# A change to a kernel

A Trainium2 kernel in raw Bass. Each change is traced through the code before it is run; then its result is given, and at the end why.

## The inputs

The reference program's inputs, by name, type and shape:

~~~text
x: float32 [8, 112, 256]
ctx_768: float32 [8, 375, 192]
mask_BxS2_bf1: bool [8, 375]
L0_attn_Wq: float32 [256, 512]
L0_attn_Wkv: float32 [256, 1024]
L0_attn_Wout: float32 [512, 256]
L0_attn_lambda_q1: float32 [32]
L0_attn_lambda_k1: float32 [32]
L0_attn_lambda_q2: float32 [32]
L0_attn_lambda_k2: float32 [32]
L0_attn_gamma: float32 [64]
L0_xattn_Wq: float32 [256, 256]
L0_xattn_bq: float32 [256]
L0_xattn_Wk: float32 [192, 256]
L0_xattn_bk: float32 [256]
L0_xattn_Wv: float32 [192, 256]
L0_xattn_bv: float32 [256]
L0_xattn_Wo: float32 [256, 256]
L0_xattn_bo: float32 [256]
L0_ffn_w_up: float32 [8, 1024, 256]
L0_ffn_w_down: float32 [8, 256, 1024]
L0_ffn_b_up: float32 [8, 1024]
L0_ffn_b_down: float32 [8, 256]
L0_ffn_w_router: float32 [8, 256]
L1_attn_Wq: float32 [256, 256]
L1_attn_bq: float32 [256]
L1_attn_Wk: float32 [256, 256]
L1_attn_bk: float32 [256]
L1_attn_Wv: float32 [256, 256]
L1_attn_bv: float32 [256]
L1_attn_Wo: float32 [256, 256]
L1_attn_bo: float32 [256]
L1_xattn_Wq: float32 [256, 256]
L1_xattn_Wk: float32 [192, 256]
L1_xattn_Wv: float32 [192, 256]
L1_xattn_Wo: float32 [256, 256]
L1_ffn_gate_w: float32 [256, 8]
L1_ffn_gate_b: float32 [8]
L1_ffn_w1: float32 [8, 256, 1024]
L1_ffn_b1: float32 [8, 1024]
L1_ffn_w2: float32 [8, 1024, 256]
L1_ffn_b2: float32 [8, 256]
L2_attn_Wq: float32 [256, 256]
L2_attn_bq: float32 [256]
L2_attn_Wk: float32 [256, 256]
L2_attn_bk: float32 [256]
L2_attn_Wv: float32 [256, 256]
L2_attn_bv: float32 [256]
L2_attn_Wo: float32 [256, 256]
L2_attn_bo: float32 [256]
L2_xattn_Wq: float32 [256, 256]
L2_xattn_bq: float32 [256]
L2_xattn_Wk: float32 [192, 256]
L2_xattn_bk: float32 [256]
L2_xattn_Wv: float32 [192, 256]
L2_xattn_bv: float32 [256]
L2_xattn_Wo: float32 [256, 256]
L2_xattn_bo: float32 [256]
L2_xattn_ln_gamma: float32 [256]
L2_xattn_ln_beta: float32 [256]
L2_ffn_rhs: float32 [256, 256]
L3_attn_w_qkv: float32 [768, 256]
L3_attn_w_out: float32 [256, 256]
L3_attn_b_out: float32 [256]
L3_attn_random_features: float32 [64, 16]
L3_xattn_Wq: float32 [256, 256]
L3_xattn_bq: float32 [256]
L3_xattn_Wk: float32 [192, 256]
L3_xattn_bk: float32 [256]
L3_xattn_Wv: float32 [192, 256]
L3_xattn_bv: float32 [256]
L3_xattn_W1: float32 [256, 512]
L3_xattn_b1: float32 [512]
L3_xattn_W2: float32 [512, 256]
L3_xattn_b2: float32 [256]
L3_ffn_w1_w: float32 [1024, 256]
L3_ffn_w1_s: float32 [1024]
L3_ffn_w2_w: float32 [1024, 256]
L3_ffn_w2_s: float32 [1024]
L3_ffn_h1_w: float32 [1024, 1024]
L3_ffn_h1_s: float32 [1024]
L3_ffn_h2_w: float32 [1024, 1024]
L3_ffn_h2_s: float32 [1024]
L3_ffn_w3_w: float32 [256, 1024]
L3_ffn_w3_s: float32 [256]
~~~

## The kernel

This version passes the check below. Parts that the changes do not touch are left out, as marked.

~~~python
import math
from contextlib import ExitStack
import numpy as np
import concourse.bass as bass
from concourse import mybir
F32 = mybir.dt.float32
BF16 = mybir.dt.bfloat16
F32R = mybir.dt.float32r
U32 = mybir.dt.uint32
U8 = mybir.dt.uint8
ALU = mybir.AluOpType
ACT = mybir.ActivationFunctionType
AX_X = mybir.AxisListType.X
B, T, DM = 8, 112, 256
S2, KC, KT = 375, 96, 125
HEADS, GROUPS = 16, 4
EXPERTS, HID, HALF = 8, 1024, 448
# ... lines 18 to 23 left out
MAGIC = float(1.5 * 2 ** 23)
# ... lines 25 to 30 left out
        self.at, n = {}, 0
# ... lines 32 to 37 left out
        self.name, self.clip, self.mask, self.mlp, self.qk_norm = name, clip, mask, mlp, qk_norm
# ... lines 39 to 48 left out
        self.at, n = {}, 0
# ... lines 50 to 59 left out
        self.at, n = {}, 0
# ... lines 61 to 71 left out
        self.at, n = {}, 0
# ... lines 73 to 86 left out
SUBS = [
# ... lines 88 to 103 left out
    _s.index = _i
    _s.base = {u: int(sum(a.per.get(u, 0) * B for a in SUBS[:_i])) for u in UNITS}
ATTNS = [s for s in SUBS if isinstance(s, (Diff, Cross, Linear, Turned))]
# ... lines 107 to 111 left out
RSLOTS, RCOLS = 4, 2048
PIECE = RCOLS // 2
GLU_ITEMS = 11
RING_X, RING_GLU, RING_H1, RING_H2, RING_W3, RING_ALL = 0, 2, 4, 8, 12, 13
ROWS = 128
REGION = 8
PICKS = (2, 1)
TILES = tuple((B * T * k - EXPERTS) // ROWS + EXPERTS for k in PICKS)
REGIONS = REGION * EXPERTS + max(TILES) + 3
CHUNKS = ((0, 4), (4, 6), (6, 8))
UPCOLS = RCOLS + 8
# ... lines 123 to 141 left out
def decoder(nc, ctxT, mask, x, consts, ffn_small, packs, ring_dram, moe_up, moe_dn, out):
    ctx = ExitStack()
    with ctx:
# ... lines 145 to 151 left out
        x_res = sb("x_res", [T, B, DM])
# ... lines 153 to 158 left out
        xln = sb("xln", [T, 2, DM])
# ... lines 160 to 176 left out
        ctxb = sb("ctxb", [KC, 2, 2, S2])
        maskb = sb("maskb", [T, 2, S2], U8)
# ... lines 179 to 183 left out
        with ExitStack() as turn:
# ... lines 185 to 256 left out
            tiles_of = take(1, 3, 12)
            tile_sum = take(1, 3, 8)
# ... lines 259 to 262 left out
        with ExitStack() as turn:
            def shared(name, shape, dt=F32):
                return turn.enter_context(nc.sbuf_tensor(name, shape, dt))
            wup = shared("wup", [128, 3, UPCOLS])
            wdn = shared("wdn", [128, 3, RCOLS])
# ... lines 268 to 273 left out
            acc = take(T, B, DM)
            ygot = take(T, B, 2, DM)
            wtT = take(8, B * T)
# ... lines 277 to 298 left out
        bank = [ctx.enter_context(nc.psum_tensor(f"bank{i}", [128, 512], F32)) for i in range(8)]
# ... lines 300 to 303 left out
        def f(key, rows=128):
            a, n = FFN_AT[key]
            return ffs[0:rows, a:a + n]
        def w(sub, key, rows=128):
# ... lines 308 to 310 left out
        mask_in = [sem("mask_in0"), sem("mask_in1")]
# ... lines 312 to 315 left out
        ctx_in = [sem("ctx_in0"), sem("ctx_in1")]
        out_done = sem("out_done")
        passed = {e.engine: sem(f"passed_{n}") for n, e in (("sp", nc.sync), ("dve", nc.vector), ("pool", nc.gpsimd))}
# ... lines 319 to 331 left out
        xln_ready, xres_done = sem("xln_ready"), sem("xres_done")
        xt_ready, xt_done = sem("xt_ready"), sem("xt_done")
# ... lines 334 to 338 left out
        clear_ready, clear_done = sem("clear_ready"), sem("clear_done")
        ex_ready, route_in = sem("ex_ready"), sem("route_in")
        count_ready, slot_ready, table_ready, xs_ready = sem("count_ready"), sem("slot_ready"), sem("table_ready"), sem("xs_ready")
        sent = sem("sent")
        xrow_in, wup_in, wdn_in = ([sem(f"{k}_in{i}") for i in range(3)] for k in ("xrow", "wup", "wdn"))
        xtile_T, xtile_done = sem("xtile_T"), sem("xtile_done")
        eup_ready, eup_done = sem("eup_ready"), sem("eup_done")
# ... lines 346 to 349 left out
        dn_ready, dn_done = sem("dn_ready"), sem("dn_done")
# ... lines 351 to 358 left out
        cv_ready, cv_done = sem("cv_ready"), sem("cv_done")
# ... lines 360 to 366 left out
        crow_ready, cclip_in = sem("crow_ready"), sem("cclip_in")
# ... lines 368 to 373 left out
        def tile_of(n, i):
            return sum(TILES[:n]) + i
        def at(sub, unit, b, k):
            return START + sub.base[unit] + int(sub.per[unit]) * b + k
        def xt_at(sub, b):
            return START + B + sub.base["row"] + b + 1
# ... lines 380 to 385 left out
        def wait_xres(eng, sub, b):
            if sub.index == 0:
                eng.wait_ge(x_in, 16)
            else:
                eng.wait_ge(xres_done, START + sub.base["row"] + b + 1 - B)
# ... lines 391 to 398 left out
        def apart(eng):
            eng.sem_inc(passed[eng.engine], 1)
        def cross_steps(eng, step, drain, per=4):
            def run(b0, first, last, drained, count):
                for s in range(count):
                    b, g, p = b0 + s // per, s % per, s // per
                    back = [None] * 4
                    for k in range(4):
                        if not (first and s < k) and not (drained and s >= k):
                            back[k] = (b0 + (s - k) // per, (s - k) % per, (s - k) // per % 2)
                    step(b, g, p, back, more=not drained and not (last and p == 1),
                         one=not (first and p == 0) and not (drained and p == 1), two=not first)
# ... lines 411 to 416 left out
        def _(sp):
            sp.dma_start(cst[:, :], consts).then_inc(consts_in, 16)
            sp.dma_start(x_res[:, :, :], x.rearrange("b t d -> t b d")).then_inc(x_in, 16)
            sp.dma_start(wat[0][:, 0:ATTNS[0].cols], packs[0]).then_inc(weights_in[0], 16)
            sp.dma_start(wat[1][:, 0:ATTNS[1].cols], packs[1]).then_inc(weights_in[1], 16)
            sp.dma_start(ffs[:, :], ffn_small).then_inc(ffn_small_in, 16)
            sp.wait_ge(clear_ready, 1)
            for i in range(REGIONS // 8):
                sp.dma_start(slots[8 * i:8 * i + 8, :, :].rearrange("r p d -> (r p d)").rearrange("(p n) -> p n", p=128),
                             mlpw[:, 0, :]).then_inc(clear_done, 16)
            def pieces(sub, first, items):
                sp.wait_ge(cpv_done, at(ATTNS[7], "c4", B - 1, GROUPS))
                for i, item in enumerate(items):
                    for half in range(2):
                        j = first + 2 * i + half
                        sp.wait_ge(w_split, START + j - 1)
                        sp.dma_start(landing[:, half, :], ring_dram[item, :, half * PIECE:(half + 1) * PIECE])\
# ... lines 434 to 440 stand in the diff
                    if i not in at_tile:
                        at_tile[i] = (sp.value_load(table[0:1, 0, i:i + 1], min_val=0, max_val=EXPERTS - 1),
                                      sp.value_load(table[0:1, 1, i:i + 1], min_val=0, max_val=REGIONS - 1))
                    return at_tile[i]
                def up_weights(i):
                    g = tile_of(n, i)
                    if g >= 3:
                        sp.wait_ge(eup_done, g - 2)
                    sp.dma_start(wup[:, g % 3, :], moe_up[n, bass.ds(registers(i)[0], 1), :, :].rearrange("o p n -> (o p) n"))\
                        .then_inc(wup_in[g % 3], 16)
                def down_weights(i):
                    g = tile_of(n, i)
                    if g >= 3:
                        sp.wait_ge(edn_ready, g - 2)
                    sp.dma_start(wdn[:, g % 3, :], moe_dn[n, bass.ds(registers(i)[0], 1), :, :].rearrange("o p n -> (o p) n"))\
                        .then_inc(wdn_in[g % 3], 16)
                def rows_to(i):
                    g = tile_of(n, i)
                    if g >= 3:
                        sp.wait_ge(xtile_T, g - 2)
                    sp.dma_start(xrow[:, g % 3, :], slots[bass.ds(registers(i)[1], 1), :, :].rearrange("o p d -> (o p) d"))\
                        .then_inc(xrow_in[g % 3], 16)
                def store(i):
                    g = tile_of(n, i)
                    sp.wait_ge(edn_done, g + 1)
# ... lines 466 to 478 stand in the diff
                    if i + 3 < count:
                        rows_to(i + 3)
                        up_weights(i + 3)
                    if i:
                        store(i - 1)
# ... lines 484 to 515 stand in the diff
                    nxt = ATTNS[sub.order + 2]
                    sp.dma_start(wat[sub.slot][:, 0:nxt.cols], packs[nxt.order]).then_inc(weights_in[nxt.slot], 16)
            for sub in SUBS:
                if isinstance(sub, Cross):
                    cross_context(sub)
                    nxt = SUBS[sub.index + 1]
                    if nxt.index in (2, 5):
                        expert_tiles(nxt)
                    if nxt.index == 5:
                        for i in range(2):
# ... lines 526 to 532 stand in the diff
            sp.wait_ge(out_done, 16 * B)
        @block.tensor
        def _(pe):
            ident = c("ident")
            for s in (dk_ready, do_ready, dnT_ready, at_ready, arot_ready, as_ready, anm_ready, sp_ready, sv_ready, ln2_ready, lkv_ready, so_ready, xt_ready, up_ready,
                      dn_ready, q_T, cq_ready, ck_ready, cv_ready, cs_ready, ct_ready, cpv_done, con_T, cob_T, chid_ready, cy_ready,
                      ns_ready, nv_done, nq_ready, nk_summed):
                pe.sem_inc(s, START)
            def ctx_wait(sub, b, p):
                pe.wait_ge(ctx_in[p], 64 * sub.ctx_before + 8 * (b - p) + 16)
# ... lines 543 to 545 left out
            def rows_t(sub, b, p, ps=TL):
                pe.wait_ge(xln_ready, at(sub, "row", b, 1))
                pe.wait_ge(xt_done, xt_at(sub, b) - 1)
                for k in range(2):
                    mm = pe.transpose(ps[:, DM + k * T:DM + (k + 1) * T], xln[:, p, 128 * k:128 * k + 128], ident[0:T, 0:T])
                mm.then_inc(xt_ready, 1)
# ... lines 552 to 592 left out
            def stage_before(sub):
                wait_weights(pe, sub)
                before = SUBS[sub.index - 1]
                pe.wait_ge(dn_done, START + before.base["dn"] + int(before.per["dn"] * B))
# ... lines 597 to 1163 left out
            def cross_normed(sub):
# ... lines 1165 to 1192 left out
                def value_rows(b, p, t, out):
# ... lines 1194 to 1196 left out
                    mm.then_inc(cv_ready, 1)
# ... lines 1198 to 1210 left out
                def values(b, p):
                    pe.wait_ge(cot_in, at(sub, "t1", b, 0))
                    pe.wait_ge(v_zero, 2)
                    pe.wait_ge(cv_done, at(sub, "c3", b, 3))
# ... lines 1215 to 1230 left out
                def step(b, t, p, back, more, one, two):
                    if back[0]:
                        scores_t(b, t, p)
                    if t == 0:
                        if more:
                            pe.wait_ge(nk_ready, START + b + 1)
                            query_rows(b + 1, 1 - p)
                            pe.wait_ge(cv_done, at(sub, "c3", b, 0))
# ... lines 1239 to 1248 left out
                    if t == 1:
# ... lines 1250 to 1252 left out
                        if one:
                            if back[0]:
                                pe.wait_ge(cv_done, at(sub, "c3", b, 1))
# ... lines 1256 to 1262 left out
                        if more:
                            if one:
                                pe.wait_ge(con_step, at(sub, "t2", b, 0))
                            pe.wait_ge(cv_done, at(sub, "c3", b, 1))
                            queries_t(b + 1, 1 - p, TL)
                    if t == 2:
# ... lines 1269 to 1272 left out
                        if more:
                            pe.wait_ge(cv_done, at(sub, "c3", b, 2))
# ... lines 1275 to 1282 left out
                        if one:
                            if two:
                                pe.wait_ge(xt_done, xt_at(sub, b - 2))
# ... lines 1286 to 1291 left out
            def experts(sub, router, bias):
                n = sub.index // 3
                route_logits(n, 2, router)
                for _ in range(8 if n else 4):
                    warm(bank[3], 256)
                route_ranks(n, 2)
                for _ in range(0 if n else 10):
                    warm(bank[3], 256)
                pe.wait_ge(count_ready, 7 if n else 4)
                for t in range(B):
                    mm = pe.transpose(bank[1 + t // 4][0:8, t % 4 * T:(t % 4 + 1) * T], wts[:, t, :], ident[0:T, 0:T])
# ... lines 1303 to 1321 stand in the diff
                    pe.wait_ge(wup_in[g % 3], 16 * (g // 3 + 1))
                    if g >= 2:
                        pe.wait_ge(eup_done, g - 1)
                    for m in range(8):
                        for k in range(2):
                            mm = pe.matmul(bank[2 + 2 * (g % 2) + m // 4][:, m % 4 * ROWS:(m % 4 + 1) * ROWS],
                                           wup[:, g % 3, k * HID + 128 * m:k * HID + 128 * m + 128], xtile[:, g % 2, k, :],
# ... lines 1329 to 1331 left out
                def down(i):
                    g = tile_of(n, i)
                    pe.wait_ge(eup_done, g + 1)
                    pe.wait_ge(wdn_in[g % 3], 16 * (g // 3 + 1))
                    if g >= 2:
                        pe.wait_ge(edn_done, g - 1)
                    for k in range(8):
# ... lines 1339 to 1346 stand in the diff
                up(0)
# ... lines 1348 to 1353 stand in the diff
                for t in range(B):
                    if t >= B - 2:
                        for _ in range(3):
                            warm(bank[3], 256)
                    rows_t(sub, t, t % 2, bank[t % 2])
            def quantised(sub):
                pe.wait_ge(xt_done, xt_at(SUBS[sub.index - 1], B - 1))
# ... lines 1361 to 1368 left out
                with pe.Fori(0, B // 2) as pair:
                    b0 = pair * 2
                    for _ in range(4):
                        warm(OT, 256)
                    for p in range(2):
                        pe.wait_ge(q_step, START + 9 * b0 + 17 + p)
                        pe.wait_ge(q_done, START + b0 + p - 1)
# ... lines 1376 to 1379 left out
                    for p in range(2):
                        pe.wait_ge(q_done, START + b0 + p + 1)
                        pe.wait_ge(dn_done, START + sub.base["dn"] + b0 + p - 1)
                        for k in range(2):
                            mm = pe.matmul(bank[4 + p][0:T, 0:DM], qbT[:, p, k, :], rqT[:, k, :], start=(k == 0), stop=(k == 1))
                        mm.then_inc(dn_ready, 1)
# ... lines 1386 to 1389 left out
            def glu(sub):
                ub, db, wb = START + sub.base["up"], START + sub.base["dn"], START
# ... lines 1392 to 1396 left out
                for u in range(2):
# ... lines 1398 to 1429 left out
                    if u == 0:
                        pe.wait_ge(xt_done, xt_at(SUBS[sub.index - 1], B - 1))
                    for t in range(4 * u, 4 * u + 4):
                        pe.wait_ge(dn_done, db + t - 3)
# ... lines 1434 to 1441 left out
                        mm.then_inc(dn_ready, 1)
            pe.wait_ge(x_in, 16)
            pe.wait_ge(consts_in, 16)
            for b in range(B):
# ... lines 1446 to 1449 left out
                mm.then_inc(xt_ready, 1)
# ... lines 1451 to 1466 left out
        def _(act):
# ... lines 1468 to 1471 left out
            def rows_in(sub_row, b, ps=TL):
                act.wait_ge(xt_ready, START + sub_row + b + 1)
# ... lines 1474 to 1480 left out
            def queries_keys(sub, b, p, func):
                act.wait_ge(sp_ready, at(sub, "s1", b, 1))
                for s, key in enumerate(("bq", "bk")):
                    for m in range(2):
                        ins = nc.scalar.activation(a_x[:, p, 2 * s + m, :], bank[4][:, (2 * s + m) * T:(2 * s + m + 1) * T], func,
                                                   bias=w(sub, key)[:, m:m + 1])
# ... lines 1487 to 1512 left out
                def step(b, g, p, back, more, one, two):
                    if more:
                        queries(b + 1, 1 - p)
                    if back[0]:
                        exps(b)
                    if one:
                        output_columns_d(b - 1)
                    if more:
                        keys(b + 1, 1 - p)
                    if two:
                        rows_in(B + sub.base["row"], b - 2, OT)
                    if back[0]:
                        squares(b)
                    if more:
                        value_rows(b + 1, 1 - p)
# ... lines 1528 to 1532 left out
                def step(b, g, p, back, more, one, two):
                    if more:
                        queries_keys(sub, b + 1, 1 - p, ACT.Exp)
                        value_rows(sub, b + 1, 1 - p)
                    if two:
                        rows_in(B + sub.base["row"], b - 2, bank[5])
# ... lines 1539 to 1549 left out
                def step(b, g, p, back, more, one, two):
                    if more:
                        value_rows(sub, b + 1, 1 - p)
                    if back[0]:
                        exps(b)
                    if two:
                        rows_in(B + sub.base["row"], b - 2, bank[5])
                    if more and not isinstance(b, int) or isinstance(b, int) and b + 2 < B:
                        queries_keys(sub, b + 2, p, ACT.Identity)
# ... lines 1559 to 1586 left out
                def step(b, g, p, back, more, one, two):
                    if back[0]:
                        exps(b, (0, 1, 2))
                    if two:
                        rows_in(B + sub.base["row"], b - 2)
                    if back[0]:
                        exps(b, (3,))
                    if more:
                        squares(b + 1)
                    if back[0]:
                        keys_values(b)
                    if more:
                        table_of(ACT.Sqrt)
                        lengths(b + 1)
                        value_rows(sub, b + 1, 1 - p)
                        table_of(ACT.Exp)
# ... lines 1603 to 1607 left out
            def cross(sub):
                def q_in(b, p, src):
                    act.wait_ge(cq_ready, at(sub, "c1", b, 1))
                    for m in range(2):
                        ins = nc.scalar.activation(c_q[:, p, m, :], src[:, m * T:(m + 1) * T], ACT.Identity,
                                                   bias=w(sub, "bq")[:, m:m + 1])
# ... lines 1614 to 1618 left out
                def value_rows(b, p, t):
                    act.wait_ge(v_zero, 2)
                    act.wait_ge(cv_ready, at(sub, "c3", b, t + 1))
# ... lines 1622 to 1635 left out
                def tile(b, g, p, t):
                    act.wait_ge(cpv_done, at(sub, "c4", b, g - 1))
                    act.wait_ge(ct_ready, at(sub, "c12", b, 3 * g + t + 1))
                    nc.scalar.copy(c_pts[:, g % 2, t, :], bank[4 + (3 * g + t) % 2][0:KT, 0:4 * T]).then_inc(ct0_done, 1)
                def hidden(b):
                    act.wait_ge(chid_ready, at(sub, "m1", b, 1))
                    for m in range(4):
                        ins = nc.scalar.activation(c_hT[:, m, :], TL[:, m * T:(m + 1) * T], ACT.Relu,
                                                   bias=w(sub, "b1")[:, m:m + 1])
# ... lines 1645 to 1681 left out
            def cross_normed(sub):
                def queries_in(b, p, src):
                    act.wait_ge(cq_ready, at(sub, "c1", b, 1))
                    nc.scalar.copy(c_q[:, p, :, :], src[:, 0:2 * T].rearrange("p (m n) -> p m n", m=2)).then_inc(cq_done, 1)
# ... lines 1686 to 1689 left out
                def value_rows(b, p, t, src):
                    act.wait_ge(v_zero, 2)
                    act.wait_ge(cv_ready, at(sub, "c3", b, t + 1))
# ... lines 1693 to 1707 left out
                def step(b, t, p, back, more, one, two):
                    if back[0]:
                        exps(b, t, p, (0, 1))
                    if t in (0, 1) and more:
                        keys(b + 1, 1 - p, t, bank[5])
                    if back[0]:
                        exps(b, t, p, (2,))
                        if t < 2:
                            value_rows(b, p, t, (TL, bank[4])[t])
                        exps(b, t, p, (3,))
                    if t == 1 and more:
                        queries_in(b + 1, 1 - p, TL)
                    if t == 2 and back[0]:
                        value_rows(b, p, 2, bank[5])
                    if t == 2 and two:
                        rows_in(B + sub.base["row"], b - 2)
                cross_steps(act, step, 6, per=3)
            def experts(sub, func):
# ... lines 1726 to 1729 left out
                nc.scalar.copy(wtT[:, HALF:2 * HALF], bank[2][0:8, 0:HALF]).then_inc(wt_done, 1)
                for i in range(TILES[n]):
                    g = tile_of(n, i)
                    act.wait_ge(wup_in[g % 3], 16 * (g // 3 + 1))
                    if g >= 2:
                        act.wait_ge(edn_ready, g - 1)
                    for m in range(8):
                        if m % 4 == 0:
                            act.wait_ge(eup_ready, 2 * g + m // 4 + 1)
                        ins = nc.scalar.activation(htile[:, g % 2, m, :],
                                                   bank[2 + 2 * (g % 2) + m // 4][:, m % 4 * ROWS:(m % 4 + 1) * ROWS], func,
                                                   bias=wup[:, g % 3, RCOLS + m:RCOLS + m + 1])
                    ins.then_inc(eup_done, 1)
# ... lines 1743 to 1748 stand in the diff
                nc.scalar.copy(rsb[:, :], bank[1][0:T, 0:DM]).then_inc(rq_done, 1)
                with act.Fori(0, B // 2) as pair:
                    b0 = pair * 2
                    for p in range(2):
                        act.wait_ge(q_T, START + b0 + p + 1)
                        act.wait_ge(dn_ready, START + sub.base["dn"] + b0 + p - 1)
                        nc.scalar.copy(qbT[:, p, :, :], bank[2 + p][:, 0:2 * T].rearrange("p (m n) -> p m n", m=2))\
                            .then_inc(q_done, 1)
                    for p in range(2):
                        rows_in(B + sub.base["row"], b0 + p)
# ... lines 1759 to 1793 left out
        def _(dve):
# ... lines 1795 to 1809 left out
            def rows_out(sub, b, p):
                dve.wait_ge(xt_ready, xt_at(sub, b) - 2)
                dve.wait_ge(xres_done, at(sub, "row", b, -1))
                normed(sub, b, p, int(sub.per["ln"]) - 1, xln[:, p, :]).then_inc(xln_ready, 1)
            def output_in(sub, b, done, count):
                dve.wait_ge(done, count)
# ... lines 1816 to 1827 left out
            def output_columns(sub, b):
                dve.wait_ge(cob_T, at(sub, "t1", b, 1))
                dve.tensor_tensor(c_oT, TL[:, 0:2 * T].rearrange("p (k n) -> p k n", k=2),
                                  w(sub, "bvT").unsqueeze(2).to_broadcast([128, 2, T]), ALU.add).then_inc(cob_done, 1)
# ... lines 1832 to 1836 left out
            def diff(sub):
# ... lines 1838 to 1870 left out
                def scaled(b):
# ... lines 1872 to 1876 left out
                    dve.tensor_tensor(d_on, d_on, d_rms[:, 4, :].unsqueeze(2).to_broadcast([T, 8, 64]), ALU.mult).then_inc(dn_scaled, 1)
# ... lines 1878 to 1881 left out
                def step(b, g, p, back, more, one, two):
                    if two:
                        residual(sub, b - 2, p)
                    if one:
                        mean_squares(b - 1)
                    if back[0]:
                        maxima(b)
                        maxima_in(b)
                    if one:
                        scaled(b - 1)
                    if two:
                        stats(sub, b - 2, p, 0)
                        rows_out(sub, b - 2, p)
                    if back[0]:
                        values_in(b)
# ... lines 1897 to 1908 left out
                def step(b, g, p, back, more, one, two):
                    if two:
                        residual(sub, b - 2, p)
                    if back[0]:
                        masked(b, (0, 1))
                    if two:
                        stats(sub, b - 2, p, 0)
                    if back[0]:
                        masked(b, (2, 3))
                    if two:
                        rows_out(sub, b - 2, p)
                    if one:
                        output_normed(sub, b - 1)
                    if back[0]:
                        output_in(sub, b, so_ready, at(sub, "o1", b, 1))
                    if one:
                        output_columns(sub, b - 1)
# ... lines 1926 to 1955 left out
                def step(b, g, p, back, more, one, two):
                    if two:
                        residual(sub, b - 2, p)
                    if back[0]:
                        maxima(b, (0, 1))
                    if one:
                        output_in(sub, b - 1, so_ready, at(sub, "o1", b, 0))
                    if back[0]:
                        maxima(b, (2, 3))
                    if more:
                        turned_sin(b + 1)
                    if back[0]:
                        maxima_in(b)
                    if one:
                        output_normed(sub, b - 1)
                    if two:
                        stats(sub, b - 2, p, 0)
                    if more:
                        turned(b + 1, 1 - p)
                    if one:
                        output_columns(sub, b - 1)
                    if two:
                        rows_out(sub, b - 2, p)
# ... lines 1979 to 1991 left out
                def step(b, g, p, back, more, one, two):
                    if two:
                        residual(sub, b - 2, p)
                        stats(sub, b - 2, p, 0)
                        rows_out(sub, b - 2, p)
                    if more:
                        queries_keys(b + 1)
                    if back[0]:
                        keys_values(b)
                    if one:
                        output_normed(sub, b - 1)
                    if one:
                        output_columns(sub, b - 1)
                    if back[0]:
                        output_in(sub, b, so_ready, at(sub, "o1", b, 1))
# ... lines 2007 to 2059 left out
            def split(high, low, src, high_done, count, done):
                dve.tensor_copy(high, src).then_inc(high_done, 1)
                dve.wait_ge(high_done, count)
# ... lines 2063 to 2106 left out
            def route_weights(n, rows):
                step = route_step[n]
                g0, g1, g2, g3, g4, g5 = (gw[:, i, rows] for i in range(6))
                if n == 0:
# ... lines 2111 to 2113 left out
                    first, second = g1, g2
                else:
# ... lines 2116 to 2125 left out
                    first, second = g4, g3
# ... lines 2127 to 2144 left out
            def route_slots(n, r):
# ... lines 2146 to 2156 left out
                step(dve.tensor_copy(slot[:, 0:PICKS[n], rows], slot_f[:, 0:PICKS[n], rows]))
                apart(dve)
                dve.sem_inc(slot_ready, 1)
            def route_scaled(sub, t0, t1):
                wait_xres(dve, sub, t1 - 1)
                for t in range(t0, t1):
                    dve.tensor_scalar(xs[:, t, :], x_res[:, t, :], gw[:, 5, t:t + 1], None, ALU.mult).then_inc(xs_ready, 1)
            def route_table(n):
                step, count = route_step[n], TILES[n]
                step(dve.memset(tiles_of[:, :, :], 0.0))
                step(dve.tensor_scalar(tile_sum[:, 0, :], bank[0][0:1, 8 * B:8 * B + 8], 1.0 / ROWS,
                                       (ROWS - 1.0) / ROWS - 0.5 + 1.0 / (4 * ROWS), ALU.mult, ALU.add))
# ... lines 2169 to 2175 stand in the diff
                numbers = c("tile", 1)[:, 0:count]
                step(dve.tensor_tensor(past[:, 0:count, :], tile_sum[:, 2, :].unsqueeze(1).to_broadcast([1, count, 8]),
                                       numbers.unsqueeze(2).to_broadcast([1, count, 8]), ALU.is_le))
                step(dve.reduce_sum(tile_at[:, 0, 0:count], past[:, 0:count, 0:7], AX_X))
                step(dve.tensor_tensor(past_n[:, 0:count, :], past[:, 0:count, :],
                                       tiles_of[:, 0, 4:12].unsqueeze(1).to_broadcast([1, count, 8]), ALU.mult))
                step(dve.reduce_sum(tile_at[:, 1, 0:count], past_n[:, 0:count, 0:7], AX_X))
                step(dve.tensor_tensor(tile_at[:, 2, 0:count], numbers, tile_at[:, 1, 0:count], ALU.subtract))
                step(dve.tensor_copy(table[:, 0, 0:count], tile_at[:, 0, 0:count]))
                step(dve.scalar_tensor_tensor(out=table[:, 1, 0:count], in0=tile_at[:, 0, 0:count], scalar=float(REGION),
                                              in1=tile_at[:, 2, 0:count], op0=ALU.mult, op1=ALU.add))
                apart(dve)
                dve.sem_inc(table_ready, 1)
# ... lines 2189 to 2237 left out
            def cross(sub):
                def row_of(b, p):
                    dve.wait_ge(mask_in[p], 8 * (b - p) + 16)
                    dve.tensor_scalar(c_row[:, p, :], maskb[:, p, :], -BIG, BIG, ALU.mult, ALU.add).then_inc(crow_ready, 1)
                def clipped(b, g, p):
                    for j in range(2):
# ... lines 2244 to 2247 left out
                        dve.tensor_scalar(c_sc[:, g % 2, j, :], bank[j][0:T, 0:S2], -CLAMP, CLAMP, ALU.max, ALU.min).then_inc(cclip_in, 1)
                    dve.wait_ge(cclip_in, 8 * b + 2 * g + 2)
                    dve.tensor_reduce(nm[:, p, 4 * g:4 * g + 2], c_sc[:, g % 2, 0:2, :], AX_X, ALU.min).then_inc(cmax_ready, 2)
                def scores_in(b, g, p, js):
# ... lines 2252 to 2254 left out
                    for j in js:
# ... lines 2256 to 2259 left out
                        if sub.mask:
                            if h == 0:
                                apart(dve)
                                dve.wait_ge(crow_ready, b + 1)
# ... lines 2264 to 2317 left out
            def experts(sub, key):
# ... lines 2319 to 2330 left out
                else:
                    route_below(1, last)
                    route_hot(1, 2)
                    dve.wait_ge(rt_exp, 4)
                    route_weights(1, last)
                    route_counts(1, 2)
                    route_scaled(sub, *CHUNKS[2])
# ... lines 2338 to 2346 stand in the diff
                    dve.wait_ge(xtile_T, g + 1)
                    if g >= 2:
                        dve.wait_ge(eup_ready, 2 * (g - 1))
                    dve.tensor_copy(xtile[:, g % 2, :, :], bank[g % 2][:, 0:2 * ROWS].rearrange("p (k r) -> p k r", k=2))\
                        .then_inc(xtile_done, 1)
                turned_in(0)
                turned_in(1)
# ... lines 2354 to 2359 stand in the diff
                        dve.wait_ge(stored[g % 3], 16 * (g // 3))
                    dve.tensor_copy(yrow[:, g % 3, :], bank[6 + g % 2][:, 0:DM]).then_inc(edn_done, 1)
                mixed = Steps(dve, mix_step, B * sum(PICKS[:n]), 2 * B)
                for t in range(B):
                    dve.wait_ge(got_in[t % 4], 16 * (2 * sum(PICKS[:n]) + PICKS[n] * (t // 4 + 1)))
                    for k in range(PICKS[n]):
                        if n == 0:
                            mixed(dve.scalar_tensor_tensor(out=acc[:, t, :], in0=ygot[:, t, k, :], scalar=gw[:, 1 + k, t:t + 1],
                                                           in1=acc[:, t, :], op0=ALU.mult, op1=ALU.add))
                        else:
                            mixed(dve.tensor_tensor(acc[:, t, :], ygot[:, t, k, :], acc[:, t, :], ALU.add))
                    dve.tensor_tensor(res[:, t % 2, :], acc[:, t, :], x_res[:, t, :], ALU.add).then_inc(ln_dve, 1)
# ... lines 2372 to 2375 left out
            def quantised(sub):
# ... lines 2377 to 2391 left out
                with dve.Fori(0, B // 2) as pair:
                    b0 = pair * 2
# ... lines 2394 to 2411 left out
                    wait_xres(dve, sub, b0 + 1)
                    dve.wait_ge(q_T, START + b0)
                    apart(dve)
                    for k in range(9):
                        for p in range(2):
                            if k:
                                dve.wait_ge(q_step, START + 9 * b0 + 2 * k - 1 + p)
# ... lines 2419 to 2421 left out
                    for p in range(2):
                        b = b0 + p
                        dve.wait_ge(dn_ready, START + sub.base["dn"] + b + 1)
                        dve.scalar_tensor_tensor(out=junk[:, :], in0=bank[4 + p][0:T, 0:DM], scalar=qs[0:T, p, 4:5],
                                                 in1=rsb[:, :], op0=ALU.mult, op1=ALU.mult).then_inc(dn_done, 1)
                        dve.wait_ge(dn_done, START + sub.base["dn"] + b + 1)
# ... lines 2428 to 2431 left out
            def glu(sub):
                ub, db = START + sub.base["up"], START + sub.base["dn"]
# ... lines 2434 to 2436 left out
                dve.wait_ge(cy_ready, at(SUBS[10], "y1", B - 1, 1))
# ... lines 2438 to 2441 left out
                for u in range(2):
                    first = GLU_ITEMS * u
                    for m in range(24):
                        c = 24 * u + m
                        if m == 0 and u:
                            dve.wait_ge(dn_ready, db + 4)
# ... lines 2448 to 2464 left out
                    for b in range(4 * u, 4 * u + 4):
                        p = b % 2
                        wait_xres(dve, sub, b)
                        dve.wait_ge(dn_ready, db + b + 1)
                        if b == 3:
                            item(GLU_ITEMS + 1)
                        dve.tensor_tensor(junk[:, :], bank[4 + b % 4][0:T, 0:DM], f("s3row", T), ALU.mult).then_inc(dn_done, 1)
                        dve.wait_ge(dn_done, db + b + 1)
                        dve.tensor_tensor(res[:, p, :], junk[:, :], x_res[:, b, :], ALU.add).then_inc(ln_dve, 1)
                        stats(sub, b, p, 0)
                        for done in [b - 1] * (b > 4 * u) + [b] * (b == 4 * u + 3):
                            dve.wait_ge(xres_done, at(sub, "row", done, -1))
                            normed(sub, done, done % 2, 0, xln[:, done % 2, :]).then_inc(xln_ready, 1)
# ... lines 2478 to 2504 left out
        def _(pool):
# ... lines 2506 to 2519 left out
            def keep_rows(sub, b, p):
                pool.wait_ge(xln_ready, at(sub, "row", b, 1))
                apart(pool)
                nc.gpsimd.tensor_copy(x_res[:, bass.ds(b, 1), :].rearrange("p o n -> p (o n)"), xln[:, p, :])\
                    .then_inc(xres_done, 1)
# ... lines 2525 to 2549 left out
                def step(b, g, p, back, more, one, two):
                    if one:
                        root(b - 1)
                    if more:
                        rows_for(sub, b + 1, 1 - p)
                    if two:
                        ln_root(sub, b - 2, p, 0)
                        keep_rows(sub, b - 2, p)
                    if back[0]:
                        residual_rows(sub, b, p)
# ... lines 2560 to 2568 left out
                def step(b, g, p, back, more, one, two):
                    if more:
                        rows_for(sub, b + 1, 1 - p)
                    if two:
                        ln_root(sub, b - 2, p, 0)
                    if more:
                        queries(b + 1, 1 - p)
                    if two:
                        keep_rows(sub, b - 2, p)
                    if back[0]:
                        residual_rows(sub, b, p)
# ... lines 2580 to 2595 left out
                def step(b, g, p, back, more, one, two):
                    if more:
                        rows_for(sub, b + 1, 1 - p)
                        turned_cos(b + 1, 1 - p)
                    if two:
                        ln_root(sub, b - 2, p, 0)
                    if more:
                        queries(b + 1, 1 - p)
                    if two:
                        keep_rows(sub, b - 2, p)
                    if back[0]:
                        residual_rows(sub, b, p)
# ... lines 2608 to 2615 left out
                def step(b, g, p, back, more, one, two):
                    if two:
                        ln_root(sub, b - 2, p, 0)
                    if more:
                        rows_for(sub, b + 1, 1 - p)
                    if two:
                        keep_rows(sub, b - 2, p)
                    if back[0]:
                        residual_rows(sub, b, p)
                cross_steps(pool, step, 2, per=1)
            def send_rows(n, t0, t1):
# ... lines 2627 to 2629 left out
                wait_xres(pool, SUBS[3 * n + 2], t1 - 1)
                for t in range(t0, t1):
                    if n:
                        pool.wait_ge(xs_ready, t + 1)
                    for k in range(PICKS[n]):
                        pool.indirect_dma_start(slot_rows, bass.IndirectOffsetOnAxis(slot[:, k, t:t + 1], 0),
                                                xs[:, t, :] if n else x_res[:, t, :], None).then_inc(sent, 16)
# ... lines 2637 to 2653 left out
                def step(b, g, p, back, more, one, two):
                    if g == 1 and more:
                        spread(b + 1, 1 - p)
                    if sub.clip and back[1]:
                        clip(*back[1])
                    if two and g == y_at + 1:
                        ln_root(sub, b - 2, p, 0)
                    if two and g == y_at + 2:
                        keep_rows(sub, b - 2, p)
                    if g == 3 and back[0]:
                        residual_rows(sub, b, p)
                    if sub.index in (1, 4) and isinstance(b, int) and b >= B - 2:
                        s = 4 * (b - B + 2) + g
                        if sub.index == 1 and 4 <= s < 8:
                            send_rows(0, s - 4, s - 3)
                        elif sub.index == 4 and 6 <= s < 8:
                            send_rows(1, 2 * s - 12, 2 * s - 10)
                        elif s == 11:
                            send_rows(sub.index // 3, *CHUNKS[1])
                cross_steps(pool, step, 8 if sub.mlp else 7)
            def cross_normed(sub):
                def rows_for(b, p):
# ... lines 2676 to 2678 left out
                    nc.gpsimd.tensor_copy(xTb[:, p, :, :], xT[:, :, bass.ds(b * T, T)]).then_inc(nx_ready, 1)
# ... lines 2680 to 2707 left out
                def step(b, t, p, back, more, one, two):
                    if t == 0:
                        if more:
                            query_root(b + 1, 1 - p)
                        if two:
                            ln_root(sub, b - 2, p, 0)
                        if more:
                            key_squares(b + 1, 1 - p, 0)
                    if t == 1:
                        if back[0]:
                            residual_rows(b, p)
                        if more:
                            key_squares(b + 1, 1 - p, 1)
                            spread(b + 1, 1 - p)
                        if two:
                            ln_root(sub, b - 2, p, 1)
                    if t == 2:
                        if more:
                            key_root(b + 1, 1 - p)
                        if two:
                            keep_rows(sub, b - 2, p)
                        if more and not isinstance(b, int) or isinstance(b, int) and b + 2 < B:
                            rows_for(b + 2, p)
# ... lines 2731 to 2743 left out
            def routed(sub):
                n = sub.index // 3
                send_rows(n, *CHUNKS[2])
                def fetch(t):
                    for k in range(PICKS[n]):
                        pool.indirect_dma_start(ygot[:, t, k, :], None, slot_rows,
                                                bass.IndirectOffsetOnAxis(slot[:, k, t:t + 1], 0)).then_inc(got_in[t % 4], 16)
                for i in range(3):
                    last = max(tile_of(n, j) for j in range(TILES[n]) if tile_of(n, j) % 3 == i)
                    pool.wait_ge(stored[i], 16 * (last // 3 + 1))
                for t in range(3):
                    fetch(t)
                ln_root(sub, 0, 0, 0)
                for b in range(B):
                    if b + 3 < B:
# ... lines 2759 to 2765 stand in the diff
                elif isinstance(sub, Linear):
                    linear(sub)
                elif isinstance(sub, Turned):
                    (rope if sub.rope else causal)(sub)
                elif isinstance(sub, Cross):
                    (cross_normed if sub.qk_norm else cross)(sub)
                else:
                    feed_forward(sub)
# ... lines 2774 to 2794 left out
        at, n = sub.at[key]
# ... lines 2796 to 2813 left out
def kernel(**inputs):
# ... lines 2815 to 2824 left out
        at, n = CONST_AT[key]
# ... lines 2826 to 2828 left out
        at, n = FFN_AT[key]
# ... lines 2830 to 2842 left out
    def biases(name, head):
        return {"bq": _columns_of(a[name + "_bq"]), "bk": _columns_of(a[name + "_bk"]),
                "bvT": _columns_of(_by_group(a[name + "_bv"], head))}
# ... lines 2846 to 2879 left out
    moe_up, moe_dn = np.zeros((2, EXPERTS, 128, UPCOLS), np.float32), np.zeros((2, EXPERTS, 128, RCOLS), np.float32)
# ... lines 2881 to 2903 left out
~~~

## The check

Each version is built for the chip and then run in the instruction-level simulator with its race detector on. The run must end, and the outputs must be finite and agree with the reference within bounds. A version can fail by a data race, a semaphore race, a deadlock, NaN or inf, wrong values, a read of memory that it has not written, or a refusal by the build. The simulator fills memory that was never written with NaN and refuses most reads of bytes that still belong to an earlier tile.

## Change 1, to the kernel above

~~~diff
--- before.py
+++ after.py
@@ -434,7 +434,6 @@
                             .then_inc(land_in[half], 16)
             def expert_tiles(sub):
                 n = sub.index // 3
-                sp.wait_ge(table_ready, n + 1)
                 count = TILES[n]
                 at_tile = {}
                 def registers(i):
@@ -466,13 +465,20 @@
                     sp.dma_start(slots[bass.ds(registers(i)[1], 1), :, :].rearrange("o p d -> (o p) d"), yrow[:, g % 3, :])\
                         .then_inc(stored[g % 3], 16)
                     del at_tile[i]
-                up_weights(0)
-                down_weights(0)
+                g = tile_of(n, 0)
+                sp.wait_ge(xt_ready, xt_at(SUBS[sub.index - 1], B - 1))
+                sp.dma_start(wdn[:, g % 3, :], moe_dn[n, 0, :, :]).then_inc(wdn_in[g % 3], 16)
+                next_weights(SUBS[sub.index - 1])
+                first_context(SUBS[sub.index + 2])
+                sp.wait_ge(table_ready, n + 1)
+                registers(0)
+                registers(1)
+                sp.wait_ge(sent, 16 * B * sum(PICKS[:n + 1]))
+                rows_to(0)
+                rows_to(1)
                 up_weights(1)
-                sp.wait_ge(sent, 16 * B * sum(PICKS[:n + 1]))
-                for i in range(3):
-                    rows_to(i)
                 down_weights(1)
+                rows_to(2)
                 up_weights(2)
                 down_weights(2)
                 for i in range(count):
@@ -484,32 +490,43 @@
                     if i + 3 < count:
                         down_weights(i + 3)
                 store(count - 1)
+            def load_context(sub, b, p, first):
+                if not first:
+                    sp.wait_ge(cv_ready, at(sub, "c3", b - 2, 3))
+                    apart(sp)
+                elif sub.index > 1:
+                    sp.wait_ge(cv_ready, at(SUBS[sub.index - 3], "c3", B - 1, 3))
+                if sub.mask:
+                    if not first:
+                        sp.wait_ge(crow_ready, b - 1)
+                        apart(sp)
+                    sp.dma_start(maskb[:, p, :], mask[bass.ds(b, 1), :].to_broadcast([T, S2])).then_inc(mask_in[p], 16)
+                sp.dma_start(ctxb[:, p, :, :], ctxT[bass.ds(b, 1), :, :, :].rearrange("o k c n -> (o k) c n"))\
+                    .then_inc(ctx_in[p], 16)
+            def first_context(sub):
+                load_context(sub, 0, 0, True)
+                load_context(sub, 1, 1, True)
             def cross_context(sub):
-                def load(b, p, first):
-                    if not first:
-                        sp.wait_ge(cv_ready, at(sub, "c3", b - 2, 3))
-                        apart(sp)
-                    elif sub.index > 1:
-                        sp.wait_ge(cv_ready, at(SUBS[sub.index - 3], "c3", B - 1, 3))
-                    if sub.mask:
-                        if not first:
-                            sp.wait_ge(crow_ready, b - 1)
-                            apart(sp)
-                        sp.dma_start(maskb[:, p, :], mask[bass.ds(b, 1), :].to_broadcast([T, S2])).then_inc(mask_in[p], 16)
-                    sp.dma_start(ctxb[:, p, :, :], ctxT[bass.ds(b, 1), :, :, :].rearrange("o k c n -> (o k) c n"))\
-                        .then_inc(ctx_in[p], 16)
-                load(0, 0, True)
-                load(1, 1, True)
+                if sub.index in (1, 10):
+                    first_context(sub)
                 next_weights(SUBS[sub.index - 1])
                 if sub.mlp:
                     sp.wait_ge(xt_ready, xt_at(SUBS[sub.index - 1], B - 1))
                     for j in range(4):
                         sp.dma_start(wat[0][:, j * PIECE:(j + 1) * PIECE], ring_dram[RING_GLU + j // 2, :, j % 2 * PIECE:(j % 2 + 1) * PIECE])\
                             .then_inc(first_in, 16)
+                if sub.index in (1, 4):
+                    n = sub.index // 3
+                    g = tile_of(n, 0)
+                    if n == 0:
+                        sp.wait_ge(clear_done, 16 * (REGIONS // 8))
+                    else:
+                        sp.wait_ge(eup_done, g - 2)
+                    sp.dma_start(wup[:, g % 3, :], moe_up[n, 0, :, :]).then_inc(wup_in[g % 3], 16)
                 with sp.Fori(1, B // 2) as pair:
                     b0 = pair * 2
-                    load(b0, 0, False)
-                    load(b0 + 1, 1, False)
+                    load_context(sub, b0, 0, False)
+                    load_context(sub, b0 + 1, 1, False)
             def next_weights(sub):
                 if sub.order + 2 < len(ATTNS):
                     sp.wait_ge(xt_ready, xt_at(sub, B - 1))
@@ -526,7 +543,8 @@
                             sp.dma_start(mlpw[:, i, :], ring_dram[RING_X + i, :, :]).then_inc(mlp_in, 16)
                     if nxt.index == 11:
                         pieces(nxt, 4, (2 * list(range(RING_GLU, RING_ALL)))[2:])
-                    next_weights(sub)
+                    if nxt.index not in (2, 5):
+                        next_weights(sub)
             for b in range(B):
                 sp.wait_ge(xres_done, START + SUBS[11].base["row"] + b + 1)
                 sp.dma_start(out[b, :, :], x_res[:, b, :]).then_inc(out_done, 16)
@@ -1303,19 +1321,21 @@
                 mm.then_inc(wt_T, 1)
                 pe.wait_ge(wt_done, n + 1)
                 db = START + sub.base["dn"]
-                for t in range(B):
-                    pe.wait_ge(dn_done, db + t - 3)
-                    pe.matmul(bank[4 + t % 4][0:T, 0:DM], wtT[:, t * T:(t + 1) * T], f(bias, 8),
-                              start=True, stop=True).then_inc(dn_ready, 1)
                 count = TILES[n]
                 def turned(i):
                     g = tile_of(n, i)
                     pe.wait_ge(xrow_in[g % 3], 16 * (g // 3 + 1))
                     if g >= 2:
                         pe.wait_ge(xtile_done, g - 1)
+                    if 4 <= i < B + 4:
+                        pe.wait_ge(dn_done, db + i - 3)
                     for k in range(2):
                         mm = pe.transpose(bank[g % 2][:, k * ROWS:(k + 1) * ROWS], xrow[:, g % 3, 128 * k:128 * k + 128], ident)
                     mm.then_inc(xtile_T, 1)
+                def biases(t):
+                    g = tile_of(n, t + 2)
+                    pe.matmul(bank[g % 2][0:T, DM:2 * DM], wtT[:, t * T:(t + 1) * T], f(bias, 8),
+                              start=True, stop=True).then_inc(dn_ready, 1)
                 def up(i):
                     g = tile_of(n, i)
                     pe.wait_ge(xtile_done, g + 1)
@@ -1339,8 +1359,7 @@
                         mm = pe.matmul(bank[6 + g % 2][:, 0:DM], htile[:, g % 2, k, :], wdn[:, g % 3, k * DM:(k + 1) * DM],
                                        start=(k == 0), stop=(k == 7))
                     mm.then_inc(edn_ready, 1)
-                pe.wait_ge(dn_done, db + B)
-                for _ in range(8 if n else 0):
+                for _ in range(8):
                     warm(bank[3], 256)
                 turned(0)
                 turned(1)
@@ -1348,6 +1367,8 @@
                 for i in range(count):
                     if i + 2 < count:
                         turned(i + 2)
+                    if i < B:
+                        biases(i)
                     if i + 1 < count:
                         up(i + 1)
                     down(i)
@@ -1743,6 +1764,7 @@
             def new_rows(sub):
                 for b in range(B):
                     rows_in(B + sub.base["row"], b, bank[b % 2])
+                    nc.scalar.copy(x_res[:, b, :], xln[:, b % 2, :]).then_inc(xres_done, 1)
             def quantised(sub):
                 act.wait_ge(rq_T, 1)
                 nc.scalar.copy(rqT[:, :, :], bank[0][:, 0:512].rearrange("p (k n) -> p k n", k=2)).then_inc(rq_done, 1)
@@ -2169,7 +2191,7 @@
                 apart(dve)
                 dve.sem_inc(route_in, 1)
                 step(dve.tensor_scalar(tile_sum[:, 1, :], tile_sum[:, 0, :], MAGIC, None, ALU.add))
-                step(dve.tensor_scalar(tiles_of[:, 0, 4:12], tile_sum[:, 1, :], -MAGIC, None, ALU.add))
+                step(dve.tensor_scalar(tiles_of[:, 0, 4:12], tile_sum[:, 1, :], -MAGIC, 1.0, ALU.add, ALU.max))
                 step(dve.tensor_tensor(tiles_of[:, 1, 4:12], tiles_of[:, 0, 4:12], tiles_of[:, 0, 3:11], ALU.add))
                 step(dve.tensor_tensor(tiles_of[:, 2, 4:12], tiles_of[:, 1, 4:12], tiles_of[:, 1, 2:10], ALU.add))
                 step(dve.tensor_tensor(tile_sum[:, 2, :], tiles_of[:, 2, 4:12], tiles_of[:, 2, 0:8], ALU.add))
@@ -2338,9 +2360,6 @@
                     route_slots(1, 2)
                     route_table(1)
                 db = START + sub.base["dn"]
-                for t in range(B):
-                    dve.wait_ge(dn_ready, db + t + 1)
-                    dve.tensor_copy(acc[:, t, :], bank[4 + t % 4][0:T, 0:DM]).then_inc(dn_done, 1)
                 count = TILES[n]
                 def turned_in(i):
                     g = tile_of(n, i)
@@ -2354,6 +2373,9 @@
                 for i in range(count):
                     if i + 2 < count:
                         turned_in(i + 2)
+                    if i < B:
+                        dve.wait_ge(dn_ready, db + i + 1)
+                        dve.tensor_copy(acc[:, i, :], bank[tile_of(n, i) % 2][0:T, DM:2 * DM]).then_inc(dn_done, 1)
                     g = tile_of(n, i)
                     dve.wait_ge(edn_ready, g + 1)
                     if g >= 3:
@@ -2759,7 +2781,6 @@
                         fetch(b + 3)
                     if b + 1 < B:
                         ln_root(sub, b + 1, (b + 1) % 2, 0)
-                    keep_rows(sub, b, b % 2)
             for sub in SUBS:
                 if isinstance(sub, Diff):
                     diff(sub)
~~~

### Trace

1. Hunks in order.
- `expert_tiles`: the `table_ready` wait moves later.
- Its preload: tile 0's `wdn` load uses expert 0 before the table. `next_weights` and the next cross stage's context follow. `table_ready`, `sent`, rows and the remaining weights come after.
- `load_context`/`first_context` are split out; tile 0's `wup` load moves into the cross stage.
- The main SP loop skips `next_weights` ahead of subs 2 and 5.
- PE: bias matmuls move from banks 4 to 7 to columns 256:512 of banks 0/1, one per tile. `dn_done` waits move into `turned`, and eight warms run for both n.
- ACT `new_rows`: copies `xln` to `x_res` and increments `xres_done`.
- DVE: tile counts are clamped to at least 1, and the `acc` copies move into the tile loop.
- Pool `routed`: `keep_rows` is removed.

2. Constants. B*T = 896. TILES = (1784//128+8, 888//128+8) = (21, 14). REGIONS = 64+21+3 = 88, so 11 clears. `tile_of(1,0)` = 21, slot 0.

3. Is expert 0 right for tile 0? The clamp `-MAGIC, 1.0, ALU.add, ALU.max` gives expert 0 at least one tile, so tile 0 has `past` = 0 and expert 0, region 0. Does the clamp overflow the tile count? With every expert non-empty the bound is floor((N-8)/128)+8, that is 21 and 14. An empty expert counted as 1 leaves N rows over seven others: floor((1792-7)/128)+7+1 = 21, and floor((896-7)/128)+8 = 14. It fits.

4. Slot counts. For n=0, `wup_in[0]` reaches 16 from the early load and PE/ACT wait 16*(0+1). For n=1, g=21: `sp.wait_ge(eup_done, g - 2)` waits 19, so tile 18, the last user of slot 0, has been read by PE and ACT. Its increment is the eighth and the wait is 16*8. For `wdn` at g=21 the explicit edn wait is gone, but SP's earlier `store(20)` waited `edn_done` 21, which follows `edn_ready` 21. Both slots are free of tile 18. `rows_to(0)`, `rows_to(1)` and `up_weights(1)` keep their own waits, and `registers` is cached until `store` deletes it.

5. Could early `wup[:,0]` or `wdn[:,0]` land on live scratch? The second `turn` reuses space of the first, which holds `tiles_of` and `tile_sum`. The placement lines are left out. The wait `clear_done, 16 * (REGIONS // 8)` covers the clears' source `mlpw`; other overlaps cannot be decided from the printed lines.

6. Context loads. Sub 2 preloads sub 4, sub 5 preloads sub 7; `if sub.index in (1, 10)` loads the others. Each is loaded once. `cv_ready` of the cross stage three earlier is already complete when waited. `next_weights(SUBS[sub.index - 1])` runs once for crosses 1 and 4, and the loop skips it there. No cycle appears: `xt_ready` for the cross stage's last row does not depend on the table or on the new loads.

7. `x_res` by ACT. PE's `rows_t` waits `xln_ready`, transposes, increments `xt_ready`; `rows_in` waits for that, so the new copy sees written `xln`. Reuse of `xln[:, p]` for b+2 is held in the printed helpers by DVE's `xres_done, at(sub, "row", b, -1)`. Is `xres_done` raised by two unordered engines? Pool's last cross increment precedes ACT's first through the `xln_ready` and `xt_ready` chain. Pool's next increment comes in the following attention stage, downstream of later ACT instructions; the Trainium skill (ScalarE/VectorE/GpSimdE queues) calls ACT's queue strict FIFO. No fault found from the printed lines.

8. Bias counts and deadlock. PE at i=0: `turned(2)`, `biases(0)` into bank 0, `up(1)`, `down(0)`. DVE at i=0: `turned_in(2)`, wait `dn_ready` db+1, copy `acc[0]` from bank 0, raise `dn_done` db+1. PE at i=2: `turned(4)` waits `dn_done` db+1, already supplied. At i=7: `turned(9)` waits db+6, `biases(7)` writes bank 1 (g=9), DVE copies bank 7%2 = 1. `turned(11)` waits db+8. For n=1 g=23 gives bank 1 and `tile_of(1,0)%2` = 1, so the banks agree. No deadlock. The output is 256 fp32 columns within one bank, K=8 on both operands, legal.

9. Is each accumulator read kept apart from PE writes? `acc[i]` reads bank i%2. PE's next write there is `turned(i + 4)`, after `dn_done` db+i+1. The writes in between, `turned(i+3)` and `biases(i+1)`, use the other bank. This direction closes.

10. Is the other read of that bank kept apart from the bias matmul? PE at i=0:
- `turned(2)` writes bank 0 columns 0:256, `mm.then_inc(xtile_T, 1)`, value 3.
- `biases(0)` then writes bank 0 columns 256:512 at once; the function contains no wait.

DVE `turned_in(2)` waits `xtile_T` 3 and `eup_ready` 2. `up(0)` precedes `turned(2)` on PE, so both are met as `turned(2)` ends. DVE then reads `bank[g % 2][:, 0:2 * ROWS]`, bank 0, all partitions. The first PE wait after `biases(0)` that covers this read is in `up(1)`/later `turned`: for tile 2's `xtile_done` 3 it is `turned(4)` or `up(2)`, both later. Nothing orders DVE's read before `biases(0)`.

11. Could the reverse order hold, `biases(0)` before the read? DVE takes `dn_ready` db+1 only after `turned_in(2)`. The read waits only on `xtile_T`, raised by the transpose ahead. So neither order holds. In a middle trip, i=4, `turned(6)` and `biases(4)` meet `turned_in(6)` on bank 0; the last is i=7, tile 9, bank 1. For n=1, tile 23 gives bank 1. It happens on all 16 bias rows.

12. Do disjoint columns save it? The PSUM page of the Trainium skill says a TensorE write and a VectorE read of one bank and quadrant at once raise the collision error even at disjoint columns, and says to guard by bank and quadrant. Output rows 0:112 touch all four quadrants, and DVE reads all 128 partitions. The accesses are adjacent in time: the transpose's completion releases DVE while PE proceeds to a 256-column fp32 matmul.

13. Other bank moves. `turned(0)` into bank 0 follows `xrow_in`, behind SP's `table_ready`, hence after DVE's `bank[0]` count read. `turned(1)` into bank 1 follows `wt_done`. Warms use bank 3, which `wtT` copies do not; earlier readers there are in left-out lines. The removed block's banks 6/7 go directly to `down`.

14. Weighing. Values, slot counts and the tile-0 expert are consistent. The possible overlap of step 5 stays undecided. The unordered PE write and DVE read of one PSUM bank is in the printed lines on every schedule, first met at tile 2 of the first expert stage. The forecast is a reported data race in the form of a bank conflict; the remaining doubt is whether disjoint columns of one bank get flagged.

Verdict before the run: it fails with a data race (chance of passing: 36 in 100).

### Result

The version failed with a data race.

~~~text
PsumBankConflict: PSUM bank conflict (core 0): DVE READ(bank0) and the earlier PE WRITE(bank0) both use PSUM bank 0, partitions 0-31, and nothing orders them: the earlier instruction is PE instruction #1978 and engine DVE is only synchronized with PE instructions through #1977.
Prior Instruction I-4260 :  PE Matmult out=[dt.float32@bank0_set+256:[[512, 112], [1, 256]]] in=[dt.float32@ffs_set+16:[[1352, 8], [1, 256]], dt.float32@route_set+6144:[[7200, 8], [1, 112]]] start_tensor_calc=True stop_tensor_calc=True tile_size=(32, 128) tile_position=(0, 0)  update:S[dn_ready]++1
Current Instruction I-18337 : DVE TensorCopy wait:S[eup_ready]>=2 out=[dt.float32@xtile_set:[[512, 128], [1, 256]]] in=[dt.float32@bank0_set:[[512, 128], [1, 256]]]  update:S[xtile_done]++1
~~~

## Trying a fix

Step 10 found it: PE #1978, I-4260, is the `biases(0)` matmul into bank 0 from column 256; I-18337 is the `turned_in(2)` copy, synchronized only through #1977. `biases` must wait for that read's `xtile_done` on all sixteen rows.

~~~diff
--- before.py
+++ after.py
@@ -1335,4 +1335,5 @@
                 def biases(t):
                     g = tile_of(n, t + 2)
+                    pe.wait_ge(xtile_done, g + 1)
                     pe.matmul(bank[g % 2][0:T, DM:2 * DM], wtT[:, t * T:(t + 1) * T], f(bias, 8),
                               start=True, stop=True).then_inc(dn_ready, 1)
~~~

The count `g + 1` is raised by `turned_in(t + 2)`, so its read ends before the bias matmul. That copy needs `xtile_T` from the transpose just issued and `eup_ready` from `up(t)`, issued a trip earlier; DVE's preceding trip needs only earlier `down` work and stores, so no cycle appears. The early weight loads over shared space, undecided in step 5, could still show a second fault, but success is likelier. Chance of passing: 80 in 100.

The patched version passed the check.

The run confirms that the added wait closes the conflict in the simulator; the patched version was not run on a chip. It cures the fault, and all sixteen calls share the line. Given up is the overlap of PE work with that read. In the forecast, "needs only earlier `down` work and stores" omits `dn_ready`, already raised by the previous bias matmul, and the `xtile_T` and `eup_ready` waits of that trip's `turned_in`, met by earlier PE work; "issued a trip earlier" misses `up(0)`, issued before the loop.

## Why change 1 failed

The deciding rule is guarding by bank and quadrant, not by column. The Trainium skill's PSUM page states it and the message applies it.

In the passing kernel the bias matmuls used `bank[4 + t % 4]`, in a separate block before the transposes, paced by `dn_ready` and `dn_done`, while `turned_in` reads banks 0 and 1.

A chip could be harmed too, where the two accesses overlap in time: for that case the same page reports PSUM_COLLISION, status 1004 and mostly wrong read data.

The trace in hindsight. The forecast was right, by the real cause. Steps 10 and 12 decided it. The message settles the doubt in step 14: disjoint columns of one bank are flagged. Step 13's pairing of `turned(0)` with bank 0 holds for n=0 alone; for n=1 tile 21 gives bank 1 and tile 22 bank 0, and both stay behind `table_ready` and `wt_done`. Step 9's "bank i%2" likewise fits n=0 alone: for n=1 `acc[i]` reads the bank of tile 21 + i, and the order that step finds holds there too. Step 10 first names `up(1)`, which waits only for `xtile_done` 2; the first PE wait that covers the read of tile 2 is the one for 3 in `up(2)`, a trip later. Step 11's "waits only on `xtile_T`" leaves out the `eup_ready` wait that step 10 and the message show; it is met before `biases(0)` and orders nothing after it. Step 5's doubt about early weight loads over scratch rested on left-out placement lines; the patched version keeps those loads and passes, so the checker found no fault there. Step 7's ordering of later Pool increments of `xres_done`, and step 13 on earlier readers of the banks, also leaned on unseen lines; the pass agrees with them for the simulator only.

To carry over. When a matmul is moved into spare columns of a PSUM bank that another engine reads or writes on the same 32-partition quadrants, check that it sits before the increment releasing that access, or behind a wait for the access to end; disjoint columns give no protection.
